# A change to a kernel

A Trainium2 kernel in raw Bass. Each change is traced through the code before it is run; then its result is given, and at the end why.

## The inputs

The reference program's inputs, by name, type and shape:

~~~text
L0_attn_a_x: float32 [8, 256, 128]
L0_attn_a_Wq: float32 [128, 128]
L0_attn_a_Wk: float32 [128, 128]
L0_attn_a_Wv: float32 [128, 128]
L0_attn_a_Wo: float32 [128, 128]
L0_attn_b_w_qkv: float32 [128, 3072]
L0_attn_b_w_out: float32 [1024, 128]
L0_ffn_gate_w: float32 [8, 128]
L0_ffn_gate_b: float32 [8]
L0_ffn_w1: float32 [8, 256, 128]
L0_ffn_b1: float32 [8, 256]
L0_ffn_w3: float32 [8, 256, 128]
L0_ffn_b3: float32 [8, 256]
L0_ffn_w2: float32 [8, 128, 128]
L0_ffn_b2: float32 [8, 128]
L0_ffn_sw1: float32 [256, 128]
L0_ffn_sb1: float32 [256]
L0_ffn_sw3: float32 [256, 128]
L0_ffn_sb3: float32 [256]
L0_ffn_sw2: float32 [128, 128]
L0_ffn_sb2: float32 [128]
L1_attn_a_W_Q: float32 [128, 128]
L1_attn_a_W_K: float32 [128, 128]
L1_attn_a_W_V: float32 [128, 128]
L1_attn_a_W_O: float32 [128, 128]
L1_attn_b_W_up: float32 [128, 256]
L1_attn_b_b_up: float32 [256]
L1_attn_b_conv_w: float32 [128, 3]
L1_attn_b_conv_b: float32 [128]
L1_attn_b_W_delta: float32 [128, 128]
L1_attn_b_b_delta: float32 [128]
L1_attn_b_W_B: float32 [128, 64]
L1_attn_b_b_B: float32 [64]
L1_attn_b_W_C: float32 [128, 64]
L1_attn_b_b_C: float32 [64]
L1_attn_b_A_log: float32 [128, 64]
L1_attn_b_D_skip: float32 [128]
L1_attn_b_W_down: float32 [128, 128]
L1_attn_b_b_down: float32 [128]
L1_ffn_gate_w: float32 [32, 128]
L1_ffn_w_gate_up: float32 [32, 128, 128]
L1_ffn_w_down: float32 [32, 64, 128]
L1_ffn_shared_w_gate_up: float32 [128, 128]
L1_ffn_shared_w_down: float32 [64, 128]
~~~

## The kernel

This version passes the check below. Parts that the changes do not touch are left out, as marked.

~~~python
from contextlib import ExitStack
import concourse.bass as bass
from concourse import mybir
LAYERS = 8
PASSES = 4
ALU = mybir.AluOpType
ACT = mybir.ActivationFunctionType
AX_X = mybir.AxisListType.X
F32 = mybir.dt.float32
BF16 = mybir.dt.bfloat16
F32R = mybir.dt.float32r
P = 128
T = 512
NT = T // P
L = 256
NB = T // L
H = 16
DA = 8
DB = 64
# ... lines 20 to 31 left out
def tables():
# ... lines 33 to 35 left out
    half = layout([("sel0", (E0 + 1) * P), ("sel1", (E1 // 2) * P), ("pick", 16 * P), ("lower", P), ("ones", P), ("hide", P),
# ... lines 37 to 53 left out
class Core:
    def __init__(self, nc, ctx, const_in, half_in, weights_in, up_in):
        self.nc, self.ctx = nc, ctx
        self.const_in, self.half_in, self.weights_in, self.up_in = const_in, half_in, weights_in, up_in
        self.const_at, self.half_at, self.group_at = tables()
        sb = self.sb
        self.const = sb("const", [P, self.const_at[1]])
        self.half = sb("half", [P, self.half_at[1]], BF16)
# ... lines 62 to 70 left out
        self.banks = ctx.enter_context(nc.psum_tensor("banks", [P, 8, 512], F32))
        self.bank = [self.banks[:, i, :] for i in range(8)]
        self.tokens = [ctx.enter_context(nc.semaphore(f"tokens{p}")) for p in range(PASSES)]
        self.half_loaded = ctx.enter_context(nc.semaphore("half_loaded"))
        self.loaded_first = ctx.enter_context(nc.semaphore("loaded_first"))
        self.loaded = ctx.enter_context(nc.semaphore("loaded"))
        self.w_loaded = [ctx.enter_context(nc.semaphore(f"w_loaded{g}")) for g in range(6)]
        self.up_loaded = [ctx.enter_context(nc.semaphore(f"up_loaded{n}")) for n in range(2)]
# ... lines 79 to 82 left out
    def sb(self, name, shape, dt=F32):
        return self.ctx.enter_context(self.nc.sbuf_tensor(name, shape, dt, side="left"))
    def hold_weights(self, ctx, groups):
        for g in groups:
            self.weights[g] = ctx.enter_context(
                self.nc.sbuf_tensor(f"weights{g}", [P, self.group_at[g][1]], F32, side="left"))
    def hold_up(self, ctx, n):
        width = self.up_at[n][1]
        self.up_high[n] = ctx.enter_context(self.nc.sbuf_tensor(f"up_high{n}", [P, width], F32R, side="left"))
        self.up_low[n] = ctx.enter_context(self.nc.sbuf_tensor(f"up_low{n}", [P, width], F32R, side="left"))
    def hold_whole(self, ctx, n, side):
        self.up_whole[n] = ctx.enter_context(
            self.nc.sbuf_tensor(f"up_whole{n}", [P, self.up_at[n][1]], F32, side=side))
    def room(self, number):
        home, side = ExitStack(), ("right", "left")[number % 2]
        def sb(name, shape, dt=F32):
            return home.enter_context(self.nc.sbuf_tensor(f"{name}_{number}", shape, dt, side=side))
        return home, sb
    def table(self, act, name):
        if self.table_set != name:
            act.preload_act_table_set(name)
            self.table_set = name
    def load_tables(self, sp):
        rest = self.const_at[0]["cosq"][0]
        sp.dma_start(self.weights[0][:], self.weights_in[0]).then_inc(self.w_loaded[0], 16)
        sp.dma_start(self.const[:, rest:], self.const_in[:, rest:]).then_inc(self.loaded, 16)
        sp.dma_start(self.up_whole[0][:], self.up_in[0]).then_inc(self.up_loaded[0], 16)
        sp.dma_start(self.half[:], self.half_in).then_inc(self.half_loaded, 16)
        for g in range(1, 6):
            sp.dma_start(self.weights[g][:], self.weights_in[g]).then_inc(self.w_loaded[g], 16)
    def c(self, name):
        at, width = self.const_at[0][name]
        return self.const[:, at:at + width]
# ... lines 116 to 124 left out
    def semaphores(self, layer, names):
        self.generations.pop(0).close()
        self.generations.append(self.ctx.enter_context(ExitStack()))
        self.opened += 1
        return {n: self.generations[-1].enter_context(self.nc.semaphore(f"{layer}{self.opened}_{n}")) for n in names}
    def zero_stale(self, engine, mine):
        if self.stale is not None and self.stale != mine:
            for nums in runs(sorted(s.num for s in self.stale.values())):
                engine.sem_clear(nums)
        self.stale = mine
# ... lines 135 to 142 left out
class Chain:
    def __init__(self, sem):
        self.sem, self.count = sem, 0
    def on(self, engine):
        def link(ins):
            self.count += 1
            ins.then_inc(self.sem, 1)
            engine.wait_ge(self.sem, self.count)
        return link
class Following:
    def __init__(self, piece, engine, nxt, host):
        self.piece, self.engine, self.done = piece, engine, 0
# ... lines 155 to 160 left out
    def rest(self):
        while self.done < self.count:
            self.piece(self.engine, 0, self.done)
            self.done += 1
class Stage:
    def __init__(self, s, home, pieces, within, tensor, scalar, gpsimd, vector, run, prepared=None, sync=None):
        self.s, self.home, self.pieces, self.within, self.run = s, home, pieces, within, run
# ... lines 168 to 171 left out
def keep_clock(k, pe, n, bank=5):
    for _ in range(n):
        pe.matmul(k.bank[bank][:], k.h("identb"), k.half[:, 0:512], start=True, stop=True)
def turn_in(k, x_in, nxt):
# ... lines 176 to 178 left out
    with ExitStack() as ctx:
        tok = ctx.enter_context(nc.sbuf_tensor("tok_in", [P, PASSES, NT, P], F32, side="left"))
        block = ctx.enter_context(nc.Block(no_gpsimd_drain=True))
        @block.sync
        def _(sp):
            k.zero_stale(sp, s)
            first = k.const_at[0]["cosq"][0]
            sp.dma_start(tok[:, 0], x_in[0].rearrange("(j p) d -> p j d", p=P)).then_inc(k.tokens[0], 16)
            sp.dma_start(k.const[:, 0:first], k.const_in[:, 0:first]).then_inc(k.loaded_first, 16)
            for p in range(1, PASSES):
                sp.dma_start(tok[:, p], x_in[p].rearrange("(j p) d -> p j d", p=P)).then_inc(k.tokens[p], 16)
            k.load_tables(sp)
        @block.tensor
        def _(pe):
            pe.wait_ge(k.loaded_first, 16)
            def turn(p):
                pe.wait_ge(k.tokens[p], 16)
                if p == 3:
                    pe.wait_ge(s["copied"], 1)
                for j in range(NT):
                    ins = pe.transpose(k.bank[BANKS[p]][:, j * P:(j + 1) * P], tok[:, p, j, :], k.c("ident"))
                ins.then_inc(s["turned"], 1)
            turn(0)
            pe.wait_ge(s["copied"], 1)
            nxt.tensor(pe, 0, 0)
            turn(1)
            nxt.tensor(pe, 0, 1)
            turn(2)
            turn(3)
            for n in range(2, nxt.pieces):
                nxt.tensor(pe, 0, n)
        @block.scalar
        def _(act):
            k.table(act, "natural_log_exp_and_others")
            for n in range(nxt.pieces):
                nxt.scalar(act, 0, n)
        @block.gpsimd
        def _(pool):
            for n in range(nxt.pieces):
                nxt.gpsimd(pool, 0, n)
        @block.vector
        def _(dve):
            dve.memset(k.base[:], 0.0)
            for p in range(PASSES):
                dve.wait_ge(s["turned"], p + 1)
# ... lines 224 to 253 stand in the diff
    pe.matmul(out, w_high, x_low, start=False, stop=False)
    return pe.matmul(out, w_low, x_high, start=False, stop=True)
PREP = ["n_cent", "n_sq", "n_copy", "n_var", "n_ln", "n_rstd", "n_out", "x_high", "x_low"]
def prepare_tensor(k, pe, s, p, n):
    if n == 0:
        pe.matmul(k.bank[7][:], k.c("centre"), k.x[:, p, :], start=True, stop=True).then_inc(s["n_cent"], 1)
# ... lines 260 to 263 left out
def prepare_scalar(k, act, s, p, n):
    if n == 0:
# ... lines 266 to 269 left out
        act.activation(k.xc[:], k.bank[7][:], ACT.Copy).then_inc(s["n_copy"], 1)
    if n == 1:
        act.wait_ge(s["n_var"], p + 1)
        k.table(act, "natural_log_exp_and_others")
        act.activation(k.sq[:], k.bank[7][:], ACT.Ln, bias=k.c("eps")).then_inc(s["n_ln"], 1)
        act.wait_ge(s["n_ln"], p + 1)
        act.activation(k.sq[:], k.sq[:], ACT.Exp, scale=-0.5).then_inc(s["n_rstd"], 1)
# ... lines 277 to 279 left out
def cut_scalar(k, act, s, p, x_high):
    act.wait_ge(s["n_out"], p + 1)
    act.activation(x_high[:, p % 2, :], k.xn[:, p % 2, :], ACT.Copy).then_inc(s["x_high"], 1)
# ... lines 283 to 286 left out
ROUTE = ["logits", "r_diff", "r_exp", "r_mask", "r_count", "r_split", "r_turned", "r_rows"]
def route_logits(k, pe, s, p, g, experts):
    pe.wait_ge(s["n_out"], p + 1)
    for j in range(NT):
        ins = pe.matmul(k.bank[7][:, j * experts:(j + 1) * experts], k.xn[:, p % 2, j * P:(j + 1) * P],
                        k.w(g, "gate"), start=True, stop=True)
    ins.then_inc(s["logits"], 1)
def route_counts(k, pe, s, p, experts, mask):
    pe.wait_ge(s["r_mask"], p + 1)
    for j in range(NT + 1):
        out = k.bank[7][:, j * experts:(j + 1) * experts]
        for i in range(min(j, NT)):
            ins = pe.matmul(out, k.h("ones"), mask[:, i, :], start=(i == 0), stop=(i == j - 1 and j == NT))
        if j < NT:
            ins = pe.matmul(out, k.h("lower"), mask[:, j, :], start=(j == 0), stop=True)
    ins.then_inc(s["r_count"], 1)
def route_turn(k, pe, s, p, split):
    pe.wait_ge(s["r_split"], p + 1)
    rows = split.shape[2]
    turned = k.bank[7][:].bitcast(BF16)
    for j in range(NT):
        ins = pe.transpose(turned[0:rows, j * P:(j + 1) * P], split[:, j, :], k.h("identb"))
    ins.then_inc(s["r_turned"], 1)
def route_exp(act, s, p, buf):
    act.wait_ge(s["r_diff"], p + 1)
    act.activation(buf["exp"][:], buf["diff"][:], ACT.Exp).then_inc(s["r_exp"], 1)
def route_vector(k, dve, s, link, buf, p, n, experts, choices, bias, seg, cap):
    E = experts
    logits = k.bank[7][:, 0:NT * E].rearrange("p (j e) -> p j e", e=E)
# ... lines 316 to 319 left out
    cw = buf["cw"][:, :, 0:E]
# ... lines 321 to 361 left out
        link(dve.tensor_copy(part(0), buf["cw"][:]))
# ... lines 363 to 366 left out
    if n == 5:
        dve.wait_ge(s["r_turned"], p + 1)
        rows = 3 * W
        dve.tensor_copy(buf["rows"][0:rows, p % 2, :], k.bank[7][:].bitcast(BF16)[0:rows, 0:T]) \
            .then_inc(s["r_rows"], 1)
def route_buffers(sb, experts, width, base):
    full = [P, NT, experts]
    buf = {n: sb("r_" + n, full) for n in ("diff", "exp", "score", "over", "equal", "rank")}
    buf["best"] = sb("r_best", [P, NT, 8])
    buf["top"], buf["sum"] = sb("r_top", [P, NT]), sb("r_sum", [P, NT])
    buf["cw"], buf["rest"] = sb("r_cw", [P, NT, width]), sb("r_rest", [P, NT, width])
    buf["split"] = sb("r_split", [P, NT, 3 * width], BF16)
    buf["rows"] = sb("r_rows", [P, 2, T], BF16)
# ... lines 380 to 382 left out
def linear_attention(k, number):
    nc = k.nc
    G, N = 0, DA
# ... lines 386 to 388 left out
    s = k.semaphores("lin", ["q", "k", "links", "q_low", "k_low", "feat", "ksum", "prod", "den", "floor", "inv", "qn",
                             "v", "kv", "state", "weighted", "y", "done", "keep", "up_high", "up_low"] + PREP)
    w = lambda name: k.w(G, name)
    links = Chain(s["links"])
    home, sb = k.room(number)
    q, qn, kk = sb("lin_q", [P, T]), sb("lin_qn", [P, 2, T]), sb("lin_k", [P, 2, T])
    q_low, k_low = sb("lin_q_low", [P, T]), sb("lin_k_low", [P, T])
    ksum, prod, inv = sb("lin_ksum", [P, T]), sb("lin_prod", [P, T]), sb("lin_inv", [P, T])
    def tensor(pe, p, n):
# ... lines 398 to 413 left out
        if n == 5:
# ... lines 415 to 417 left out
            if p >= 1:
                pe.wait_ge(s["floor"], p)
            pe.matmul(k.bank[5][:], k.c("heads"), prod[:], start=True, stop=True).then_inc(s["den"], 1)
    def scalar(act, p, n):
        link = links.on(act)
        if n == 0:
            if p == 0:
                act.wait_ge(k.loaded_first, 16)
            prepare_scalar(k, act, s, p, 0)
        if n == 1:
            prepare_scalar(k, act, s, p, 1)
        if n == 2:
            if p >= 1:
                act.wait_ge(s["feat"], 2 * p)
            act.wait_ge(s["q"], p + 1)
            link(act.activation(q_low[:], k.bank[3][:], ACT.Relu, scale=-1.0))
            act.activation(q_low[:], q_low[:], ACT.Exp, scale=-1.0).then_inc(s["q_low"], 1)
# ... lines 435 to 440 stand in the diff
        if n == 4:
            pool.wait_ge(s["ksum"], p + 1)
            pool.tensor_tensor(prod[:], ksum[:], q[:], ALU.mult).then_inc(s["prod"], 1)
        if n == 6:
            pool.wait_ge(s["inv"], p + 1)
            pool.tensor_tensor(qn[:, p % 2, :], q[:], inv[:], ALU.mult).then_inc(s["qn"], 1)
    def vector(dve, p, n):
        if n == 3:
# ... lines 449 to 453 left out
            if p >= 1:
                dve.wait_ge(s["qn"], p)
            dve.scalar_tensor_tensor(q[:], k.bank[3][:], 0.0, q_low[:], ALU.max, ALU.add).then_inc(s["feat"], 1)
            dve.wait_ge(s["k_low"], p + 1)
            dve.scalar_tensor_tensor(kk[:, p % 2, :], k.bank[4][:], 0.0, k_low[:], ALU.max, ALU.add) \
                .then_inc(s["feat"], 1)
        if n == 4:
            dve.wait_ge(s["feat"], 2 * p + 2)
            dve.tensor_tensor_scan(ksum[:], k.bank[2][:], kk[:, p % 2, :], 0.0, ALU.mult, ALU.add) \
# ... lines 463 to 471 stand in the diff
        with nc.Block(no_gpsimd_drain=True) as block:
            programs(nxt, block, kv, state, weighted)
    def programs(nxt, block, kv, state, weighted):
        @block.sync
        def _(sp):
            k.zero_stale(sp, s)
        @block.tensor
        def _(pe):
# ... lines 480 to 493 left out
            def project(g):
                p, e = g // N, g % N
                pe.wait_ge(s["weighted"], g + 1)
                if e == 0 and p >= 1:
                    pe.wait_ge(s["done"], p)
# ... lines 499 to 505 left out
                    value(g + 2)
                ahead(g // N + 1, g % N)
                if g >= 1:
                    project(g - 1)
            project(ALL - 1)
            follow.rest()
# ... lines 512 to 523 stand in the diff
            follow = Following(nxt.gpsimd, pool, nxt, "lin")
            gpsimd(pool, 0, 6)
            for g in range(ALL):
                p, e = g // N, g % N
                pool.wait_ge(s["state"], g + 1)
                if e == 0:
                    pool.wait_ge(s["qn"], p + 1)
                if g >= 2:
                    pool.wait_ge(s["y"], g - 1)
                pool.tensor_tensor(weighted[:, g % 2, :], state[:, g % 2, :], qn[:, p % 2, :], ALU.mult) \
# ... lines 534 to 545 left out
        def _(dve):
            follow = Following(nxt.vector, dve, nxt, "lin")
            def residual(p):
                dve.wait_ge(s["y"], N * (p + 1))
                dve.tensor_tensor(k.x[:, p, :], k.x[:, p, :], k.bank[6][:], ALU.add).then_inc(s["done"], 1)
# ... lines 551 to 569 left out
    return Stage(s, home, 5, {}, tensor, scalar, gpsimd, vector, run)
def biased_ffn(k, number):
    nc = k.nc
    G, N, W = 1, E0 + 1, E0 + 1
    CW = (4, 6)
    ALL = PASSES * N
    s = k.semaphores("ffn0", ["dve", "h", "cw", "h1", "h3", "gate", "linear", "tanh", "act", "down",
                              "cw_turned", "cw_rows", "summed", "done"] + PREP + ROUTE)
    w = lambda name: k.w(G, name)
    links = Chain(s["dve"])
    home, sb = k.room(number)
# ... lines 581 to 583 left out
    def tensor(pe, p, n):
# ... lines 585 to 598 left out
        if n == 8:
            pe.wait_ge(s["r_rows"], p + 1)
# ... lines 601 to 603 left out
    def scalar(act, p, n):
        if n == 0:
            prepare_scalar(k, act, s, p, 0)
        if n == 2:
            prepare_scalar(k, act, s, p, 1)
        if n == 3:
            cut_scalar(k, act, s, p, x_high)
        if n == 5:
            route_exp(act, s, p, buf)
        if n == 8:
            act.wait_ge(s["cw_turned"], p + 1)
            act.activation(cwr[0:W, p % 2, :], k.bank[7][0:W, :], ACT.Copy).then_inc(s["cw_rows"], 1)
# ... lines 616 to 619 left out
        link = links.on(dve)
# ... lines 621 to 630 left out
    def run(nxt):
        s1 = [sb(f"ffn0_s1{c}", [P, 2, T]) for c in "gl"]
        hg, hl = sb("ffn0_hg", [P, 2, T]), sb("ffn0_hl", [P, 2, T])
        th = sb("ffn0_th", [P, 2, T])
        p1 = sb("ffn0_p1", [P, T])
        a = sb("ffn0_a", [P, 2, T])
        with nc.Block(no_gpsimd_drain=True) as block:
            programs(nxt, block, s1, hg, hl, th, p1, a)
    def programs(nxt, block, s1, hg, hl, th, p1, a):
        @block.sync
        def _(sp):
            k.zero_stale(sp, s)
        @block.tensor
        def _(pe):
# ... lines 645 to 661 left out
            def spread_weights(g):
                p, e = g // N, g % N
                if e == 0:
                    pe.wait_ge(s["r_rows"], p + 1)
                if g >= 2:
                    pe.wait_ge(s["act"], g - 1)
                pe.matmul(k.bank[CW[g % 2]][:], k.h("sel0")[0:3 * W, e * P:(e + 1) * P], buf["rows"][0:3 * W, p % 2, :],
                          start=True, stop=True).then_inc(s["cw"], 1)
            def down(g):
                p, e = g // N, g % N
                pe.wait_ge(s["act"], g + 1)
                if e == 0 and p >= 1:
                    pe.wait_ge(s["done"], p)
                pe.matmul(k.bank[5][:], w(f"w2{e}"), a[:, g % 2, :], start=(e == 0), stop=False) \
                    .then_inc(s["down"], 1)
# ... lines 677 to 694 left out
        def _(act):
# ... lines 696 to 707 left out
            for g in range(ALL):
# ... lines 709 to 714 left out
                act.activation(th[:, g % 2, :], hg[:, g % 2, :], ACT.Tanh, scale=ALPHA / 2).then_inc(s["tanh"], 1)
# ... lines 716 to 723 left out
        def _(pool):
            follow = Following(nxt.gpsimd, pool, nxt, "ffn0")
            for g in range(ALL):
                pool.wait_ge(s["h3"], 2 * g + 1)
                pool.tensor_scalar(hg[:, g % 2, :], hg[:, g % 2, :], LIMIT, -BIG, ALU.min, ALU.max) \
                    .then_inc(s["gate"], 1)
                pool.wait_ge(s["h3"], 2 * g + 2)
                pool.tensor_scalar(hl[:, g % 2, :], hl[:, g % 2, :], LIMIT, -LIMIT, ALU.min, ALU.max) \
                    .then_inc(s["linear"], 1)
                if g // N + 1 < PASSES:
                    gpsimd(pool, g // N + 1, g % N)
                else:
                    follow.slot(g % N)
            follow.rest()
        @block.vector
        def _(dve):
# ... lines 740 to 748 left out
            def residual(p):
                dve.wait_ge(s["summed"], p + 1)
                dve.tensor_tensor(k.x[:, p, :], k.x[:, p, :], k.bank[5][:], ALU.add).then_inc(s["done"], 1)
            hidden(0)
            hidden(1)
            for g in range(ALL):
                dve.wait_ge(s["tanh"], g + 1)
# ... lines 756 to 760 left out
                dve.wait_ge(s["cw"], g + 1)
                if g >= 2:
                    dve.wait_ge(s["down"], g - 1)
                dve.tensor_tensor(a[:, g % 2, :], p1[:], k.bank[CW[g % 2]][:], ALU.mult).then_inc(s["act"], 1)
# ... lines 765 to 775 left out
def rotary_attention(k, number):
# ... lines 777 to 783 left out
    s = k.semaphores("rot", ["proj", "roped", "q", "k", "km", "vm", "cleared", "scores", "max", "probs", "turned", "pt", "pv",
# ... lines 785 to 788 left out
    table = lambda name: spread(k.c(name), [P, NB, L], 1)
    two = lambda ap: ap.rearrange("p (b t) -> p b t", b=NB)
    home, sb = k.room(number)
# ... lines 792 to 794 left out
    def tensor(pe, p, n):
        if n == 6:
# ... lines 797 to 801 left out
            if p >= 2:
                pe.wait_ge(s["done"], p - 1)
# ... lines 804 to 819 left out
    def scalar(act, p, n):
        if n == 6:
            prepare_scalar(k, act, s, p, 0)
        if n == 7:
            prepare_scalar(k, act, s, p, 1)
        if n == 13:
            act.wait_ge(s["proj"], 5 * p + 5)
            act.wait_ge(s["cleared"], 1)
            for c in range(4):
                heads = vm[:, p % 2].rearrange("p t (j c) x -> p t j c x", c=4)
                ins = act.activation(heads[:, :, :, c, c * DA:(c + 1) * DA],
                                     k.bank[7][:].rearrange("p (t j c e) -> p t j c e", t=NT, j=4, c=4)[:, :, :, c, :],
                                     ACT.Copy)
            ins.then_inc(s["vm"], 1)
# ... lines 834 to 858 left out
    def run(nxt):
        pin = sb("rot_pin", [P, RING, 2, 3 * P])
        pt = sb("rot_pt", [P, 2, 2, 3 * P])
        low = sb("rot_low", [P, RING, 2, 2])
        den, inv = sb("rot_den", [P, 2, NT, H]), sb("rot_inv", [P, NT, H])
        wide = sb("rot_wide", [P, NT, H, DA])
        raw, ot = sb("rot_raw", [P, T]), sb("rot_ot", [P, T])
        k.hold_whole(home, 1, "right")
        with nc.Block(no_gpsimd_drain=True) as block:
            programs(nxt, block, pin, pt, low, den, inv, wide, raw, ot)
    def programs(nxt, block, pin, pt, low, den, inv, wide, raw, ot):
        @block.sync
        def _(sp):
            sp.dma_start(k.up_whole[1][:], k.up_in[1]).then_inc(k.up_loaded[1], 16)
            k.zero_stale(sp, s)
        @block.tensor
        def _(pe):
            follow = Following(nxt.tensor, pe, nxt, "rot")
            def ahead(p, n):
# ... lines 878 to 880 left out
                if n == 6:
                    pe.wait_ge(s["vm"], PASSES)
                    pe.wait_ge(s["done"], PASSES - 1)
# ... lines 884 to 903 left out
            def turn(i):
                pe.wait_ge(s["probs"], i + 1)
                if i >= 1:
                    pe.wait_ge(s["pt"], i)
                for m in range(2):
                    for n in range(3):
                        ins = pe.transpose(k.bank[4 + m][:, n * P:(n + 1) * P],
                                           pin[:, i % RING, m, n * P:(n + 1) * P], k.c("ident"))
                ins.then_inc(s["turned"], 1)
# ... lines 913 to 956 left out
        def _(act):
            follow = Following(nxt.scalar, act, nxt, "rot")
            for i in range(ALL):
                p, b, c, jj = stage(i)
                act.wait_ge(s["max"], i + 1)
                if i >= RING:
                    act.wait_ge(s["turned"], i - RING + 1)
                if i % NS == 0 and p >= 2:
                    act.wait_ge(s["inv"], p - 1)
# ... lines 966 to 978 left out
        def _(pool):
            follow = Following(nxt.gpsimd, pool, nxt, "rot")
            pool.wait_ge(k.up_loaded[1], 16)
            def widen(p):
                pool.wait_ge(s["inv"], p + 1)
                pool.tensor_copy(wide[:], spread(inv[:], [P, NT, H, DA], 3)).then_inc(s["wide"], 1)
            for p in range(PASSES):
                if p >= 1:
                    for n in range(NS):
                        gpsimd(pool, p, n)
                if p >= 1:
                    widen(p - 1)
                for i in (2 * p, 2 * p + 1):
                    cols = cuts[i]
                    pool.tensor_copy(k.up_high[1][:, cols], k.up_whole[1][:, cols]).then_inc(s["up_high"], 1)
                    pool.wait_ge(s["up_high"], i + 1)
                    pool.tensor_tensor(k.up_low[1][:, cols], k.up_whole[1][:, cols],
                                       k.up_high[1][:, cols].bitcast(F32), ALU.subtract).then_inc(s["up_low"], 1)
            follow.rest()
            widen(PASSES - 1)
        @block.vector
        def _(dve):
# ... lines 1001 to 1006 left out
            def invert(p):
                dve.wait_ge(s["probs"], NS * (p + 1))
                if p >= 1:
                    dve.wait_ge(s["wide"], p)
                dve.reciprocal(inv[:], den[:, p % 2]).then_inc(s["inv"], 1)
            def take(p):
                dve.wait_ge(s["pv"], NS * (p + 1))
                dve.tensor_copy(raw[:], k.bank[6][:]).then_inc(s["raw"], 1)
# ... lines 1015 to 1020 left out
            def residual(p):
                dve.wait_ge(s["y"], p + 1)
                dve.tensor_tensor(k.x[:, p, :], k.x[:, p, :], k.bank[7][:], ALU.add).then_inc(s["done"], 1)
            for i in range(ALL + DEEP):
# ... lines 1025 to 1029 left out
                if i >= DEEP:
                    n = i - DEEP
                    dve.wait_ge(s["turned"], n + 1)
# ... lines 1033 to 1054 left out
def wide_attention(k, number):
# ... lines 1056 to 1060 left out
    s = k.semaphores("wide", ["proj", "moved", "v", "v_in", "scores", "max", "probs", "rden", "scaled", "turned",
                              "pt", "pv", "ot", "y", "done"] + PREP)
    at, _ = k.group_at[G][0]["wqkv"]
    wcol = lambda n: k.weights[G][:, at + n * P:at + (n + 1) * P]
    pair_of = lambda i: (i // NS, i % NS // NB, i % NB)
    home, sb = k.room(number)
# ... lines 1067 to 1087 left out
    def values(pe, c):
        p, half, j = c // 8, c % 8 // 4, c % 4
# ... lines 1090 to 1097 left out
    def move(act, n):
# ... lines 1099 to 1102 left out
        act.activation(part[:, r, :], k.bank[7][:], ACT.Copy,
                       scale=float(DB) ** -0.5 if n % 2 == 0 else 1.0).then_inc(s["moved"], 1)
    def store_values(dve, c):
        p, half, j = c // 8, c % 8 // 4, c % 4
        dve.wait_ge(s["v"], c + 1)
        if p >= 1:
            dve.wait_ge(s["pv"], NS * (p - 1) + 8 * (half + 1))
# ... lines 1110 to 1121 left out
    def scalar(act, p, n):
        if n in (0, 1):
            prepare_scalar(k, act, s, 0, n)
        if n in (3, 5):
            move(act, (n - 3) // 2)
# ... lines 1127 to 1132 left out
    def run(nxt):
        pin = sb("wide_pin", [P, RING, 2, T])
        pt = sb("wide_pt", [P, 2, 2, T])
        low, den, rden = sb("wide_low", [P, RING, 4]), sb("wide_den", [P, RING, 4]), sb("wide_rden", [P, RING, 4])
        ot = sb("wide_ot", [P, HP, T])
        with nc.Block(no_gpsimd_drain=True) as block:
            programs(nxt, block, pin, pt, low, den, rden, ot)
    def programs(nxt, block, pin, pt, low, den, rden, ot):
        @block.sync
        def _(sp):
            k.zero_stale(sp, s)
        @block.tensor
        def _(pe):
# ... lines 1146 to 1164 left out
            def turn(i):
                pe.wait_ge(s["scaled"], i + 1)
                if i >= 1:
                    pe.wait_ge(s["pt"], i)
                for m in range(2):
                    for key in range(2):
                        for t in range(2):
                            ins = pe.transpose(k.bank[4 + m][:, key * L + t * P:key * L + (t + 1) * P],
                                               pin[:, i % RING, m, t * L + key * P:t * L + (key + 1) * P], k.c("ident"))
                ins.then_inc(s["turned"], 1)
            def weigh(i):
# ... lines 1176 to 1180 left out
                if i % NS == 0 and p >= 1:
                    pe.wait_ge(s["done"], p)
# ... lines 1183 to 1227 left out
        def _(act):
            follow = Following(nxt.scalar, act, nxt, "wide")
            move(act, 2)
            for i in range(ALL + 2):
# ... lines 1232 to 1234 left out
                if i < ALL:
                    act.wait_ge(s["max"], i + 1)
                    if i >= RING:
                        act.wait_ge(s["turned"], i - RING + 1)
# ... lines 1239 to 1251 left out
                if i >= 2 and i % 2 == 1:
# ... lines 1253 to 1256 left out
                    act.activation(ot[:, pair % HP, :], k.bank[6][:], ACT.Copy).then_inc(s["ot"], 1)
            follow.rest()
        @block.gpsimd
        def _(pool):
            follow = Following(nxt.gpsimd, pool, nxt, "wide")
            for i in range(ALL):
                pool.wait_ge(s["rden"], i + 1)
                for m in range(2):
                    for t in range(2):
                        n, part = 2 * m + t, pin[:, i % RING, m, t * L:(t + 1) * L]
                        ins = pool.tensor_scalar(part, part, rden[:, i % RING, n:n + 1], 1.0, ALU.mult, ALU.mult)
                ins.then_inc(s["scaled"], 1)
                if i % NS == 8 and i // NS + 1 < PASSES:
                    prepare_gpsimd(k, pool, s, i // NS + 1)
                if i // NS == PASSES - 1:
                    follow.slot(i % NS)
            follow.rest()
        @block.vector
        def _(dve):
            follow = Following(nxt.vector, dve, nxt, "wide")
            def residual(p):
                dve.wait_ge(s["y"], p + 1)
                dve.tensor_tensor(k.x[:, p, :], k.x[:, p, :], k.bank[6][:], ALU.add).then_inc(s["done"], 1)
            def invert(i):
                dve.wait_ge(s["probs"], i + 1)
                dve.reciprocal(rden[:, i % RING, :], den[:, i % RING, :]).then_inc(s["rden"], 1)
            for i in range(ALL + 2):
                p, at_slot = i // NS, i % NS
                if i >= 2:
                    dve.wait_ge(s["turned"], i - 1)
# ... lines 1287 to 1290 left out
                if 1 <= i <= ALL:
                    invert(i - 1)
# ... lines 1293 to 1304 left out
                    residual(p - 1)
            residual(PASSES - 1)
            follow.rest()
    return Stage(s, home, 9, {"ffn0": (1, 2, 3, 4, 5, 6, 7, 8, 9)}, tensor, scalar, gpsimd, vector, run)
def capped_ffn(k, number):
    nc = k.nc
    G, N = 4, E1 // 2 + 1
# ... lines 1312 to 1318 stand in the diff
    home, sb = k.room(number)
    buf = route_buffers(sb, E1, E1, k.base[:, number // 7, :])
    x_high, x_low = sb("ffn1_x_high", [P, 2, T], F32R), sb("ffn1_x_low", [P, 2, T], F32R)
    def tensor(pe, p, n):
        if n == 0:
            if p == 0:
                pe.wait_ge(k.w_loaded[G], 16)
            if p >= 1:
                pe.wait_ge(s["r_rows"], p)
# ... lines 1328 to 1336 left out
    def scalar(act, p, n):
        if n == 0:
            prepare_scalar(k, act, s, p, 0)
        if n == 2:
            prepare_scalar(k, act, s, p, 1)
        if n == 4:
            cut_scalar(k, act, s, p, x_high)
        if n == 6:
            route_exp(act, s, p, buf)
    def gpsimd(pool, p, n):
        if n == 3:
            prepare_gpsimd(k, pool, s, p)
    def vector(dve, p, n):
        link = links.on(dve)
        if n == 4:
            cut_vector(k, dve, s, p, x_high, x_low)
        if n in (5, 6, 7, 8, 11, 13):
# ... lines 1354 to 1373 stand in the diff
                if n == 0:
                    pe.wait_ge(s["r_rows"], PASSES)
                follow.slot(n)
            def up(g):
                p, n = g // N, g % N
                if n == 0:
                    pe.wait_ge(s["n_out"], p + 1)
# ... lines 1381 to 1392 left out
            def spread_weights(g):
                p, n = g // N, g % N
                c = p * (N - 1) + n - 1
                if n == 1:
                    pe.wait_ge(s["r_rows"], p + 1)
                if c >= 2:
                    pe.wait_ge(s["act"], g - 1 if n >= 3 else g - 2)
                pe.matmul(k.bank[CW[c % 2]][:], k.h("sel1")[0:3 * E1, (n - 1) * P:n * P],
                          buf["rows"][0:3 * E1, p % 2, :], start=True, stop=True).then_inc(s["cw"], 1)
            def down(g):
                p, n = g // N, g % N
                pe.wait_ge(s["act"], g + 1)
                if n == 0 and p >= 1:
                    pe.wait_ge(s["done"], p)
                rows = rows_of(n)
                pe.matmul(k.bank[5][:], w("sd" if n == 0 else f"d{n - 1}")[0:rows, :], a[0:rows, g % (LAG + 1), :],
                          start=(n == 0), stop=(n == N - 1)).then_inc(s["down"], 1)
# ... lines 1410 to 1413 left out
            for g in range(ALL):
                if 1 <= g < ALL - 3:
                    up(g + 3)
                ahead(g // N + 1, g % N)
                if g % N:
                    spread_weights(g)
                if g >= LAG:
                    down(g - LAG)
            for g in range(ALL - LAG, ALL):
# ... lines 1423 to 1432 stand in the diff
                if g >= 2:
                    act.wait_ge(s["g_read"], g - 1)
                act.activation(th[0:rows, i, :], k.bank[i][0:rows, :], ACT.Tanh, scale=0.5).then_inc(s["tanh"], 1)
                if g >= 3 and (g - 3) // N + 1 < PASSES:
# ... lines 1437 to 1445 stand in the diff
            for p in range(1, PASSES):
                prepare_gpsimd(k, pool, s, p)
            follow.rest()
        @block.vector
        def _(dve):
            follow = Following(nxt and nxt.vector, dve, nxt, "ffn1")
            def hidden(g):
                rows = slice(0, rows_of(g % N))
                i, o = g % 2, p1[:, g % RING, :]
                dve.wait_ge(s["tanh"], g + 1)
                dve.scalar_tensor_tensor(o[rows], th[rows, i, :], 1.0, k.bank[i][rows, :], ALU.add, ALU.mult) \
                    .then_inc(s["g_read"], 1)
                dve.wait_ge(s["g_read"], g + 1)
                dve.wait_ge(s["u"], g + 1)
                dve.tensor_tensor(o[rows], o[rows], k.bank[2 + i][rows, :], ALU.mult).then_inc(s["u_read"], 1)
            def weigh(g):
                p, n = g // N, g % N
                c = p * (N - 1) + n - 1
                o = p1[:, g % RING, :]
                dve.wait_ge(s["u_read"], g + 1)
                if g >= LAG + 1:
                    dve.wait_ge(s["down"], g - LAG)
                if n == 0:
                    dve.tensor_scalar(a[0:64, g % (LAG + 1), :], o[0:64], 0.5, None, ALU.mult).then_inc(s["act"], 1)
                else:
                    dve.wait_ge(s["cw"], c + 1)
                    dve.tensor_tensor(a[:, g % (LAG + 1), :], o, k.bank[CW[c % 2]][:], ALU.mult).then_inc(s["act"], 1)
            def residual(p):
                dve.wait_ge(s["down"], (p + 1) * N)
                dve.tensor_tensor(k.x[:, p, :], k.x[:, p, :], k.bank[5][:], ALU.add).then_inc(s["done"], 1)
# ... lines 1476 to 1493 left out
    return Stage(s, home, N, {"rot": (0,) * 6 + (1, 3, 5, 7, 8, 10, 11, 12, 14, 17),
                              "ssm": (0,) * 8 + tuple(min(N, n // 3 + 1) for n in range(56))},
                 tensor, scalar, gpsimd, vector, run, prepared)
def state_space(k, number):
# ... lines 1498 to 1502 left out
    s = k.semaphores("ssm", ["left", "left_in", "right", "right_in", "tanh_r", "conv", "tanh_c", "x", "delta", "z", "e", "u",
                             "ln", "b", "b_in", "c", "c_in", "gate", "ready", "rest", "split", "packed0", "packed1", "packed2", "packed3",
                             "bc", "a", "da", "dbx", "h", "hc", "red", "gated", "down", "dve", "acts", "resets", "done"] + PREP)
    w = lambda name: k.w(G, name)
    links, acts = Chain(s["dve"]), Chain(s["acts"])
    home, sb = k.room(number)
    two = lambda ap: ap.rearrange("p (b t) -> p b t", b=NB)
    left = sb("ssm_left", [P, NB, L + 2])
# ... lines 1511 to 1519 left out
    def sync(sp, p):
        sp.wait_ge(s["split"], 6 * (p + 1))
        if p >= 2:
            sp.wait_ge(s["bc"], 2 * NP * (p - 1))
# ... lines 1524 to 1527 left out
    def tensor(pe, p, n):
        if n == 7:
# ... lines 1530 to 1534 left out
            if p >= 2:
                pe.wait_ge(s["done"], p - 1)
# ... lines 1537 to 1539 left out
        if n == 15:
            pe.wait_ge(s["n_out"], p + 1)
            pe.matmul(k.bank[7][:], w("left"), k.xn[:, p % 2, :], start=True, stop=True).then_inc(s["left"], 1)
# ... lines 1543 to 1555 left out
    def scalar(act, p, n):
        link = acts.on(act)
# ... lines 1558 to 1563 left out
        if n == 16:
            act.wait_ge(s["left"], p + 1)
# ... lines 1566 to 1570 left out
        if n == 21:
            k.table(act, "exp_and_others")
            act.wait_ge(s["right_in"], p + 1)
            act.activation(gate[:, p % 2, :], right[:], ACT.Tanh, scale=0.5).then_inc(s["tanh_r"], 1)
            act.wait_ge(s["conv"], p + 1)
            act.activation(tc[:], conv[:], ACT.Tanh, scale=0.5).then_inc(s["tanh_c"], 1)
# ... lines 1577 to 1580 left out
        if n == 29:
# ... lines 1582 to 1584 left out
            act.activation(e[:], e[:], ACT.Exp, scale=-1.0).then_inc(s["e"], 1)
# ... lines 1586 to 1591 left out
        if n == 35:
            act.wait_ge(s["u"], p + 1)
            act.activation(ln[:], u[:], ACT.Ln).then_inc(s["ln"], 1)
        if n in (39, 40):
# ... lines 1596 to 1600 left out
            act.activation(parts[:, v, 0, :], (delta, dx)[v][:], ACT.Copy).then_inc(s["split"], 1)
        if n in (43, 44, 47, 48):
            part, v = (n - 39) // 4, (n - 39) % 4
            act.wait_ge(s["rest"], 4 * p + 2 * (part - 1) + v + 1)
            act.activation(parts[:, v, part, :], rest[:, v, :], ACT.Copy).then_inc(s["split"], 1)
    def gpsimd(pool, p, n):
        if n == 12:
            prepare_gpsimd(k, pool, s, p)
        if n in (41, 42, 45, 46):
            part, v = (n - 41) // 4, (n - 41) % 2
            whole = (delta, dx)[v][:] if part == 0 else rest[:, v, :]
            pool.wait_ge(s["split"], 6 * p + 2 * part + v + 1)
            pool.tensor_tensor(rest[:, v, :], whole, parts[:, v, part, :], ALU.subtract).then_inc(s["rest"], 1)
    taps = w("conv_w")
    def vector(dve, p, n):
        link = links.on(dve)
# ... lines 1617 to 1651 left out
    def run(nxt):
        y, gated = sb("ssm_y", [P, T]), sb("ssm_gated", [P, T])
        dbx = sb("ssm_dbx", [P, AHEAD, T])
        h, hc = sb("ssm_h", [P, HOLD, T]), sb("ssm_hc", [P, HOLD, T])
        with nc.Block(no_gpsimd_drain=True) as block:
            programs(nxt, block, y, gated, dbx, h, hc)
    def programs(nxt, block, y, gated, dbx, h, hc):
        @block.sync
        def _(sp):
            k.zero_stale(sp, s)
            for p in range(1, PASSES):
                sync(sp, p)
        @block.tensor
        def _(pe):
# ... lines 1666 to 1686 left out
            def project(p):
# ... lines 1688 to 1692 left out
                pe.matmul(k.bank[7][:], w("down"), gated[:], start=True, stop=True).then_inc(s["down"], 1)
            pe.wait_ge(s["resets"], 1)
            for i in range(ALL + HOLD):
# ... lines 1696 to 1703 left out
                elif i < ALL:
                    if i % NP == 8:
                        pe.wait_ge(s["done"], PASSES - 1)
# ... lines 1707 to 1711 left out
        def _(act):
            follow = Following(nxt.scalar, act, nxt, "ssm")
            act.activation(k.a_neg[:], w("a_log"), ACT.Exp).then_inc(s["a"], 1)
            act.wait_ge(s["a"], 2)
            for i in range(ALL):
                act.wait_ge(s["bc"], 2 * i + 1)
                spot_i = two(k.bank[DELTA[i % AHEAD]])[:, :, 1:]
                act.activation(spot_i, spot_i, ACT.Exp, scale=k.a_neg[:, i % NP:i % NP + 1]).then_inc(s["da"], 1)
                if i < ALL - NP:
                    scalar(act, i // NP + 1, i % NP)
                else:
                    follow.slot(i % NP)
            follow.rest()
        @block.gpsimd
        def _(pool):
            follow = Following(nxt.gpsimd, pool, nxt, "ssm")
            for i in range(ALL):
                pool.wait_ge(s["h"], i + 1)
                if i >= HOLD:
                    pool.wait_ge(s["red"], i - HOLD + 1)
                if i % NP == 0:
                    pool.wait_ge(s["c_in"], i // NP + 1)
                pool.tensor_tensor(hc[:, i % HOLD, :], h[:, i % HOLD, :], cm[:, i // NP % 2, :], ALU.mult) \
                    .then_inc(s["hc"], 1)
                if i < ALL - NP:
                    gpsimd(pool, i // NP + 1, i % NP)
                else:
                    follow.slot(i % NP)
            follow.rest()
        @block.vector
        def _(dve):
            link = links.on(dve)
# ... lines 1744 to 1755 left out
            def residual(p):
                dve.wait_ge(s["down"], p + 1)
                dve.scalar_tensor_tensor(k.x[:, p, :], k.bank[7][:], w("b_down"), k.x[:, p, :], ALU.add, ALU.add) \
                    .then_inc(s["done"], 1)
# ... lines 1760 to 1788 left out
    return Stage(s, home, NP, {"ffn1": (8, 12, 13, 17, 19, 20, 23, 26, 29, 32, 36, 39, 41, 43, 45, 47, NP)},
                 tensor, scalar, gpsimd, vector, run, sync=sync)
def hybrid_kernel(nc, x_in, const_in, half_in, weights_in, up_in, x_out):
    with ExitStack() as ctx:
        k = Core(nc, ctx, const_in, half_in, weights_in, up_in)
        first, second = ExitStack(), ExitStack()
        k.hold_weights(first, (0, 1, 2))
        k.hold_up(first, 0)
        k.s_in = k.semaphores("turn_in", ["turned", "copied"])
        present = PLAN[0](k, 0)
        k.hold_whole(present.home, 0, "right")
        turn_in(k, x_in, present)
        for n in range(LAYERS):
            if n == 4:
# ... lines 1803 to 1813 stand in the diff
    import numpy as np
    import concourse.bacc as bacc
    from concourse.bass_utils import run_bass_kernel_spmd
    const_at, half_at, group_at = tables()
    v = {name: np.ascontiguousarray(a) for name, a in inputs.items()}
    f32 = np.dtype("float32")
    const = np.zeros((P, const_at[1]), f32)
    half = np.zeros((P, half_at[1]), f32)
# ... lines 1822 to 1829 left out
    put(const, const_at[0], "ident", np.eye(P))
# ... lines 1831 to 1834 left out
    scale = 1.0 / np.sqrt(np.float64(DA))
    cos, sin = np.cos(angle.astype(np.float64)), np.sin(angle.astype(np.float64)) * sign
    put(const, const_at[0], "cosq", cos * scale)
    put(const, const_at[0], "sinq", sin * scale)
# ... lines 1839 to 1848 left out
    put(const, const_at[0], "seg0", np.tile(np.arange(E0) != 0, NT)[None, :])
    put(const, const_at[0], "seg1", np.tile(np.arange(E1) != 0, NT)[None, :])
    for e in range(E0 + 1):
# ... lines 1852 to 1854 left out
        half[:, at:at + P] = sel
    for p in range(E1 // 2):
# ... lines 1857 to 1861 left out
        half[:, at:at + P] = sel
    for c in range(16):
# ... lines 1864 to 1868 left out
        half[:, at:at + P] = sel
    put(half, half_at[0], "lower", tri)
    put(half, half_at[0], "hide", np.where(tri.T, 0.0, -BIG))
    put(half, half_at[0], "ones", 1.0)
    put(half, half_at[0], "identb", np.eye(P))
    half = half.astype(np.dtype("bfloat16"))
# ... lines 1875 to 1949 left out
~~~

## The check

Each version is built for the chip and then run in the instruction-level simulator with its race detector on. The run must end, and the outputs must be finite and agree with the reference within bounds. A version can fail by a data race, a semaphore race, a deadlock, NaN or inf, wrong values, a read of memory that it has not written, or a refusal by the build. The simulator fills memory that was never written with NaN and refuses most reads of bytes that still belong to an earlier tile.

## Change 1, to the kernel above

~~~diff
--- before.py
+++ after.py
@@ -224,30 +224,6 @@
                 dve.tensor_copy(k.x[:, p, :], k.bank[BANKS[p]][:]).then_inc(s["copied"], 1)
             for n in range(nxt.pieces):
                 nxt.vector(dve, 0, n)
-def turn_out(k, x_out):
-    nc = k.nc
-    s = k.semaphores("turn_out", ["turned", "copied", "stored"])
-    with ExitStack() as ctx:
-        tok = ctx.enter_context(nc.sbuf_tensor("tok_out", [P, PASSES, NT, P], F32, side="left"))
-        block = ctx.enter_context(nc.Block(no_gpsimd_drain=True))
-        @block.sync
-        def _(sp):
-            k.zero_stale(sp, s)
-            for p in range(PASSES):
-                sp.wait_ge(s["copied"], p + 1)
-                sp.dma_start(x_out[p].rearrange("(j p) d -> p j d", p=P), tok[:, p]).then_inc(s["stored"], 16)
-            sp.wait_ge(s["stored"], 16 * PASSES)
-        @block.tensor
-        def _(pe):
-            for p in range(PASSES):
-                for j in range(NT):
-                    ins = pe.transpose(k.bank[p][:, j * P:(j + 1) * P], k.x[:, p, j * P:(j + 1) * P], k.c("ident"))
-                ins.then_inc(s["turned"], 1)
-        @block.vector
-        def _(dve):
-            for p in range(PASSES):
-                dve.wait_ge(s["turned"], p + 1)
-                dve.tensor_copy(tok[:, p].rearrange("p j d -> p (j d)"), k.bank[p][:]).then_inc(s["copied"], 1)
 def cut_product(pe, out, weights, tokens):
     (w_high, w_low), (x_high, x_low) = weights, tokens
     pe.matmul(out, w_high, x_high, start=True, stop=False)
@@ -435,6 +411,13 @@
             act.wait_ge(s["k"], p + 1)
             link(act.activation(k_low[:], k.bank[4][:], ACT.Relu, scale=-1.0))
             act.activation(k_low[:], k_low[:], ACT.Exp, scale=-1.0).then_inc(s["k_low"], 1)
+        if n == 6:
+            invert(act, p)
+    def invert(act, p):
+        link = links.on(act)
+        act.wait_ge(s["floor"], p + 1)
+        link(act.activation(inv[:], inv[:], ACT.Ln))
+        act.activation(inv[:], inv[:], ACT.Exp, scale=-1.0).then_inc(s["inv"], 1)
     def gpsimd(pool, p, n):
         if n == 1:
             prepare_gpsimd(k, pool, s, p)
@@ -463,9 +446,9 @@
                 .then_inc(s["ksum"], 1)
         if n == 6:
             dve.wait_ge(s["den"], p + 1)
+            if p >= 1:
+                dve.wait_ge(s["qn"], p)
             dve.tensor_scalar(inv[:], k.bank[5][:], 1e-6, None, ALU.max).then_inc(s["floor"], 1)
-            dve.wait_ge(s["floor"], p + 1)
-            dve.reciprocal(inv[:], inv[:]).then_inc(s["inv"], 1)
     def run(nxt):
         kv, state = sb("lin_kv", [P, 2, T]), sb("lin_state", [P, 2, T])
         weighted = sb("lin_weighted", [P, 2, T])
@@ -512,12 +495,14 @@
         @block.scalar
         def _(act):
             follow = Following(nxt.scalar, act, nxt, "lin")
+            scalar(act, 0, 6)
             act.wait_ge(k.up_loaded[0], 16)
             for p in range(1, PASSES):
                 for n in range(3):
                     scalar(act, p, n)
                 for cols in cuts[3 * p - 3:3 * p]:
                     act.activation(k.up_high[0][:, cols], k.up_whole[0][:, cols], ACT.Copy).then_inc(s["up_high"], 1)
+                scalar(act, p, 6)
             follow.rest()
         @block.gpsimd
         def _(pool):
@@ -1312,7 +1297,8 @@
     CW = (4, 6)
     RING, LAG = 5, 2
     ALL = PASSES * N
-    s = k.semaphores("ffn1", ["dve", "g", "u", "cw", "tanh", "g_read", "u_read", "act", "down", "done"] + PREP + ROUTE)
+    s = k.semaphores("ffn1", ["dve", "g", "u", "cw", "tanh", "g_read", "u_read", "act", "down", "done",
+                              "turned", "copied", "stored"] + PREP + ROUTE)
     w = lambda name: k.w(G, name)
     rows_of = lambda n: 64 if n == 0 else P
     links = Chain(s["dve"])
@@ -1354,20 +1340,48 @@
             route_vector(k, dve, s, link, buf, p, (5, 6, 7, 8, 11, 13).index(n), E1, K1, None, "seg1", True)
     def prepared(pe):
         pe.wait_ge(s["r_rows"], 1)
-    def run(nxt):
+    def run(nxt, x_out=None):
+        tok = sb("tok_out", [P, PASSES, NT, P]) if nxt is None else None
         th, p1, a = sb("ffn1_th", [P, 2, T]), sb("ffn1_p1", [P, RING, T]), sb("ffn1_a", [P, LAG + 1, T])
         with nc.Block(no_gpsimd_drain=True) as block:
-            programs(nxt, block, th, p1, a)
-    def programs(nxt, block, th, p1, a):
+            programs(nxt, block, th, p1, a, tok, x_out)
+    def programs(nxt, block, th, p1, a, tok, x_out):
         @block.sync
         def _(sp):
             k.zero_stale(sp, s)
             if nxt and nxt.sync:
                 nxt.sync(sp, 0)
+            if nxt is None:
+                for p in range(PASSES):
+                    whole = x_out[p].rearrange("(j p) d -> p j d", p=P)
+                    if p + 1 < PASSES:
+                        sp.wait_ge(s["copied"], p + 1)
+                        sp.dma_start(whole, tok[:, p]).then_inc(s["stored"], 16)
+                    else:
+                        for half in range(2):
+                            sp.wait_ge(s["copied"], PASSES + half)
+                            sp.dma_start(whole[:, 2 * half:2 * half + 2], tok[:, p, 2 * half:2 * half + 2]) \
+                                .then_inc(s["stored"], 16)
+                sp.wait_ge(s["stored"], 16 * (PASSES + 1))
         @block.tensor
         def _(pe):
             follow = Following(nxt and nxt.tensor, pe, nxt, "ffn1")
+            def turn(p):
+                pe.wait_ge(s["done"], p + 1)
+                pe.wait_ge(s["r_rows"], min(p + 3, PASSES))
+                if p >= 1:
+                    pe.wait_ge(s["copied"], p)
+                for j in range(NT):
+                    bank = 4 if p + 1 == PASSES and j >= 2 else 7
+                    ins = pe.transpose(k.bank[bank][:, j * P:(j + 1) * P], k.x[:, p, j * P:(j + 1) * P], k.c("ident"))
+                    if p + 1 == PASSES and j == 1:
+                        ins.then_inc(s["turned"], 1)
+                ins.then_inc(s["turned"], 1)
             def ahead(p, n):
+                if nxt is None and n == 0 and p >= 3:
+                    pe.wait_ge(s["copied"], p - 2)
+                if nxt is None and n == 15 and p >= 2:
+                    turn(p - 2)
                 if p < PASSES:
                     tensor(pe, p, n)
                     return
@@ -1423,10 +1437,15 @@
                 down(g)
             follow.rest()
             keep_clock(k, pe, WARM["residual"], bank=3)
+            if nxt is None:
+                turn(PASSES - 1)
         @block.scalar
         def _(act):
             follow = Following(nxt and nxt.scalar, act, nxt, "ffn1")
             k.table(act, "exp_and_others")
+            def take(p):
+                act.wait_ge(s["turned"], p + 1)
+                act.activation(tok[:, p].rearrange("p j d -> p (j d)"), k.bank[7][:], ACT.Copy).then_inc(s["copied"], 1)
             for g in range(ALL):
                 rows, i = rows_of(g % N), g % 2
                 act.wait_ge(s["g"], g + 1)
@@ -1437,9 +1456,20 @@
                     scalar(act, (g - 3) // N + 1, (g - 3) % N)
                 elif g >= 3:
                     follow.slot((g - 3) % N)
+                if nxt is None and g >= 3 + N and (g - 3) % N == 15:
+                    take((g - 3) // N - 1)
                 k.table(act, "exp_and_others")
             follow.rest()
-            k.table(act, "natural_log_exp_and_others")
+            if nxt is None:
+                take(PASSES - 2)
+                act.wait_ge(s["turned"], PASSES)
+                act.activation(tok[:, PASSES - 1, 0:2].rearrange("p j d -> p (j d)"), k.bank[7][:, 0:2 * P], ACT.Copy) \
+                    .then_inc(s["copied"], 1)
+                act.wait_ge(s["turned"], PASSES + 1)
+                act.activation(tok[:, PASSES - 1, 2:4].rearrange("p j d -> p (j d)"), k.bank[4][:, 2 * P:4 * P], ACT.Copy) \
+                    .then_inc(s["copied"], 1)
+            else:
+                k.table(act, "natural_log_exp_and_others")
         @block.gpsimd
         def _(pool):
             follow = Following(nxt and nxt.gpsimd, pool, nxt, "ffn1")
@@ -1803,11 +1833,13 @@
                 first.close()
                 k.hold_up(second, 1)
             following = PLAN[n + 1](k, n + 1) if n + 1 < LAYERS else None
-            present.run(following)
+            if following:
+                present.run(following)
+            else:
+                present.run(None, x_out)
             present.home.close()
             present = following
         second.close()
-        turn_out(k, x_out)
 PLAN = [linear_attention, biased_ffn, wide_attention, biased_ffn,
         rotary_attention, capped_ffn, state_space, capped_ffn]
 def kernel(**inputs):
~~~

### Trace

1. The hunks, in order.
- `turn_out` is removed, with its semaphores `turned`, `copied`, `stored`, its left-side `tok_out` and its own block.
- `linear_attention.scalar`: new `n == 6` calls `invert`, which runs Ln then Exp in place on `inv`; it touches `floor`, `links`, `inv`.
- `linear_attention.vector`, `n == 6`: adds a wait on `qn`, drops the wait on `floor` and the reciprocal.
- lin ScalarE program: `scalar(act, 0, 6)` first, `scalar(act, p, 6)` after each pass's cuts.
- `capped_ffn`: three more semaphores.
- `run`/`programs`: `tok` [128, 4, 4, 128] f32, five output DMAs, `turn(p)` into banks 7 and 4, new calls in `ahead`.
- TensorE tail: `turn(3)`. ScalarE: `take(p)` reading bank 7.
- ScalarE loop and tail: `take` calls, two half copies from banks 7 and 4.
- `hybrid_kernel`: `present.run(None, x_out)` for layer 7; the `turn_out` call goes.

2. `inv` in lin, who orders what? VectorE writes it with `tensor_scalar(inv[:], k.bank[5][:], 1e-6, ...)` and increments `floor`. ScalarE waits `floor >= p + 1`, Ln is linked to Exp through `link`, and Exp increments `inv`. GpSimd reads after `pool.wait_ge(s["inv"], p + 1)` and increments `qn`. The next VectorE write waits `qn >= p`; for p = 1, `qn` 1 follows `inv` 1, which follows both ScalarE accesses of pass 0. The new `qn` wait closes the chain.

3. `links` count. ScalarE is the only printed user in lin. Emission order equals its program order: pass 0 pieces take counts 1, 2 in the earlier block, `invert(0)` takes 3, pass 1 takes 4, 5, 6, and pass 3 ends at 12. Each wait names its own increment. Users on other engines would stand in omitted lines.

4. Can the `floor` wait close a cycle? ScalarE reaches `scalar(act, p, 6)` after its pieces 0 to 2 of pass p. `floor` p + 1 needs `den`, `prod`, `ksum`, `feat`, `k_low`, all fed by those earlier pieces. `scalar(act, p + 1, 0)` now comes after `floor` p + 1; TensorE issues `den` at n = 5 of `ahead(p)`, before n = 0 of `ahead(p + 1)`, so nothing of pass p + 1 feeds it. `pieces` is 5, so pass 0's n = 5 and n = 6 run inside `run`, as `gpsimd(pool, 0, 6)` shows for GpSimd; the TensorE and VectorE calls are left out.

5. Values. The input of Ln is at least 1e-6, so Ln is at least about -13.8 and Exp(13.8) is 1e6: finite. The Trainium skill, "ScalarE: Activation LUTs", lists exp and ln in `natural_log_exp_and_others` and gives exp a 400 ULP budget, near 5e-5 relative. `prepare_scalar` n = 1 selects that set before every `invert`, and no printed line in lin switches it. Operands are f32 SBUF with an immediate scale.

6. The value of N in `capped_ffn`. `"rot": (0,) * 6 + (10 entries)` ends at 17, and `n // 3 + 1` over 56 is capped by N; both suggest N = E1 // 2 + 1 = 17, ALL = 68. E1 itself is left out. The steps below use 17, under which n = 15 exists.

7. Call schedule. `ahead(g // N + 1, g % N)`: `turn(0)` at g = 32 (p = 2, n = 15), `turn(1)` at g = 49, `turn(2)` at g = 66, `turn(3)` in the tail. `turned` reaches 1, 2, 3, then 4 (j = 1) and 5 (j = 3). ScalarE: `(g - 3) % 17 == 15` with g >= 20 gives g = 35, `take(0)`, and g = 52, `take(1)`; g = 69 lies outside the loop, so the tail's `take(PASSES - 2)` is `take(2)`, once. `copied` runs 1, 2, 3, 4, 5. SP waits 1, 2, 3, then `PASSES + half` = 4, 5. Five DMAs give 80 = `16 * (PASSES + 1)`, the only wait on `stored`. Counts agree.

8. Bank 7 before a turn: is the router done with it? `turn(0)` waits `r_rows >= 3`, the VectorE copy out of bank 7 for pass 2, its last printed reader. `turn(1)` and `turn(2)` wait `r_rows >= 4`, plus `copied >= p` for the previous `take`. ScalarE's reads in `prepare_scalar` feed `n_out` of the same pass, which precedes `r_rows`.

9. Bank 7 after a turn. Pass 3's centre matmul at g = 34 (p = 3, n = 0) follows `pe.wait_ge(s["copied"], p - 2)` = 1. At g = 51, p = 4, the wait is 2. Does `take(0)` at ScalarE g = 35 need something TensorE issues after g = 34? It needs `g >= 36`, that is `up(35)`, issued at g = 32 by `up(g + 3)`, and `g_read >= 34`, that is `hidden(33)`, which needs `tanh` and `u` of earlier indices. ScalarE piece (3, 0) comes at g = 37, after `take(0)`. The offset of 3 fits.

10. Does `turn(0)` at g = 32 block VectorE's way to `r_rows` 3? That is vector piece n = 13 of pass 2, needing `r_turned` from an earlier TensorE slot. TensorE has issued `up` to 35, `spread_weights` to 31, `down` to 29. `weigh(g)` waits `down >= g - 2`, met up to g = 32. The VectorE loop (lines 1476 to 1493) is left out, so its lag against slot 13 cannot be counted. `done >= 1` needs `down` 17, issued at g = 18; `done >= 3` at g = 66 needs `down` 51, issued at g = 52.

11. `take(2)` runs after ScalarE's loop; `up(67)` is issued at g = 64, before `turn(2)`, so ScalarE finishes the loop freely. `turn(3)` waits `copied >= 3` and `done >= 4`.

12. Bank 4 in `turn(3)`. It is `CW[0]`, read by `weigh`. `done` 4 follows `down` 68, which follows `act` 68, the last `weigh`; `act` increments come from VectorE alone. Columns 256:512 of bank 4 are written by j = 2, 3 and read as `k.bank[4][:, 2 * P:4 * P]` after `turned >= 5`. While those transposes run, ScalarE reads bank 7 after `turned >= 4`. The Trainium skill, "PSUM — Partial Sum Buffer", says matmuls complete in program order and different banks do not collide, so j = 0 is covered by the increment on j = 1.

13. What went with `turn_out`. The block boundary ordered the residuals before the transposes; `pe.wait_ge(s["done"], p + 1)` now does. `k.x[:, p]` has no later writer. `tok` is written by ScalarE from PSUM, a legal read, and every slice is written before its DMA by the `copied` waits. `whole[:, 2 * half:2 * half + 2]` has the shape [128, 2, 128] of its source.

14. Space and semaphores. `tok` is 4 × 4 × 128 × 4 = 8192 bytes per partition in layer 7's room (left, 7 % 2 = 1), where no following stage holds a room and layer 6's home is closed. The total cannot be formed. Three semaphores join `ffn1`; the `turn_out` generation disappears.

15. Weighing. No printed line yields a certain fault. Possible ones, in order: a cycle through the unseen VectorE loop at `r_rows` (step 10), then space (step 14). The riskiest new access is the transpose into bank 7 at g = 32, closed before by `pe.wait_ge(s["r_rows"], min(p + 3, PASSES))` and after by `pe.wait_ge(s["copied"], p - 2)`. The version is expected to pass.

Verdict before the run: it passes the check (chance of passing: 75 in 100).

### Result

The version passed the check. It also gave the right result on a Trainium2 chip.

## Why change 1 passed

A near version failed with a data race:

~~~text
PsumBankConflict: PSUM bank conflict (core 0): Activation READ(banks) and the earlier PE WRITE(banks) both use PSUM bank 7, partitions 0-31, and nothing orders them: the earlier instruction is PE instruction #5677 and engine Activation is only synchronized with PE instructions through #5675.
Prior Instruction I-19601 :  PE Matmult out=[dt.float32@banks_set+3968:[[4096, 128], [1, 128]]] in=[dt.float32@const_set+256:[[2469, 128], [1, 128]], dt.float32@x_resid_set+1920:[[2048, 128], [1, 128]]] start_tensor_calc=True stop_tensor_calc=True is_transpose=True tile_size=(128, 128) tile_position=(0, 0)  update:S[ffn19_turned]++1
[cut]
~~~

From that version to this one:

~~~diff
--- before.py
+++ after.py
@@ -1373,5 +1373,6 @@
                     pe.wait_ge(s["copied"], p)
                 for j in range(NT):
-                    ins = pe.transpose(k.bank[7][:, j * P:(j + 1) * P], k.x[:, p, j * P:(j + 1) * P], k.c("ident"))
+                    bank = 4 if p + 1 == PASSES and j >= 2 else 7
+                    ins = pe.transpose(k.bank[bank][:, j * P:(j + 1) * P], k.x[:, p, j * P:(j + 1) * P], k.c("ident"))
                     if p + 1 == PASSES and j == 1:
                         ins.then_inc(s["turned"], 1)
@@ -1466,5 +1467,5 @@
                     .then_inc(s["copied"], 1)
                 act.wait_ge(s["turned"], PASSES + 1)
-                act.activation(tok[:, PASSES - 1, 2:4].rearrange("p j d -> p (j d)"), k.bank[7][:, 2 * P:4 * P], ACT.Copy) \
+                act.activation(tok[:, PASSES - 1, 2:4].rearrange("p j d -> p (j d)"), k.bank[4][:, 2 * P:4 * P], ACT.Copy) \
                     .then_inc(s["copied"], 1)
             else:
~~~

The tightest place is the split of the last pass in `turn`. There `turned` is incremented at `j == 1`, so ScalarE copies `k.bank[7][:, 0:2 * P]` after `act.wait_ge(s["turned"], PASSES)` while transposes j = 2 and 3 may still run. The line `bank = 4 if p + 1 == PASSES and j >= 2 else 7` moves those two out of bank 7, and the second copy reads `k.bank[4][:, 2 * P:4 * P]` after `turned` reaches 5.

The near version wrote all four into bank 7. Its message shows ScalarE synchronized only through #5675, and #5677 two instructions later. That transpose reads `x_resid_set+1920` = 3 × 512 + 3 × 128 (p = 3, j = 3) and writes `banks_set+3968` = 7 × 512 + 384. Two instructions before j = 3 is j = 1, whose increment brings `turned` to 4, so the reader is the first half copy, on columns 0:256.

The rule comes from the Trainium skill, "PSUM — Partial Sum Buffer", and the message agrees: two engines on one bank and quadrant collide even at disjoint columns. That page reports an error and wrong reads on trn2 (near version on a chip: not run).

Bank 4 is `CW[0]`. Its printed reader `weigh` is finished, because `pe.wait_ge(s["done"], p + 1)` = 4 follows the last `down` and `act`.

The trace in hindsight. Step 12 decided it: ScalarE reads bank 7 while j = 2 and 3 go to bank 4. Step 15 ranked the transpose at g = 32 as riskiest; the near version shows the last-pass split was a place that did break.

Step 6 inferred N = 17 with `E1` left out, and the indices in steps 7 to 12 rest on it. Steps 3 and 4 rested on omitted lines of `linear_attention`, step 10 on the omitted VectorE loop, and step 14 could not form the total.

The pass settles both open doubts: no cycle at `r_rows`, and `tok` with the three semaphores fits.

To carry over. When a change increments a semaphore partway through a run of TensorE writes so that another engine can start reading PSUM early, check that the remaining writes go to another bank or quadrant, or are ordered after that engine's read. Disjoint columns of one bank are not enough, and the borrowed bank's last reader must be ordered before the new writes.
